# A change to a kernel

A Trainium2 kernel in raw Bass. Each change is traced through the code before it is run; then its result is given, and at the end why.

## The inputs

From the reference program:

~~~python
kernel_name = 'mk_adaln_attn_ffn_d1_seqx_r8_00fdb7'
~~~

The reference program's inputs, by name, type and shape:

~~~text
x: float32 [16, 128, 256]
itok_B_0_6: int32 [16]
itok_B_0_15: int32 [16]
L0_cond_W: float32 [256, 256]
L0_cond_A: float32 [8, 16, 256]
L0_cond_Bm: float32 [8, 256, 16]
L0_cond_scalings: float32 [8]
L0_attn_Wq: float32 [256, 256]
L0_attn_bq: float32 [256]
L0_attn_Wk: float32 [256, 256]
L0_attn_bk: float32 [256]
L0_attn_Wv: float32 [256, 256]
L0_attn_bv: float32 [256]
L0_attn_Wo: float32 [256, 256]
L0_attn_bo: float32 [256]
L0_cond2_W: float32 [16, 256, 256]
L0_cond2_b: float32 [16, 256]
L0_ffn_router_weight: float32 [16, 256]
L0_ffn_router_bias: float32 [16]
L0_ffn_gate_up_proj: float32 [16, 256, 512]
L0_ffn_gate_up_proj_bias: float32 [16, 512]
L0_ffn_down_proj: float32 [16, 256, 256]
L0_ffn_down_proj_bias: float32 [16, 256]
~~~

## The kernel

This version passes the check below. Parts that the changes do not touch are left out, as marked.

~~~python
import concourse.bass as bass
from concourse import mybir
from contextlib import ExitStack
F32 = mybir.dt.float32
BF16 = mybir.dt.bfloat16
I32 = mybir.dt.int32
U32 = mybir.dt.uint32
ALU = mybir.AluOpType
ACT = mybir.ActivationFunctionType
AX = mybir.AxisListType
B = 16
S = 128
H = 256
C = H // 128
NH = 16
HD = H // NH
G = 4
GH = NH // G
RANK = 16
E = 16
D = 256
TOPK = 4
ALPHA = 1.702
LIMIT = 7.0
ROWS = B * S
NT = ROWS * TOPK // 128 + E - 1
RT = ROWS // 128
PAIRS = (NT + 3) // 2
NX = 2 * PAIRS + 5
TCOLS = E * RT + 1
PADROWS = 128
def adaln_attn_moe(nc: bass.Bass, a, out):
    ctx = ExitStack()
    with ctx:
        def sb(name, shape, dt=F32):
            return ctx.enter_context(nc.sbuf_tensor(name, shape, dt))
        def ps(name, dt=F32):
            return ctx.enter_context(nc.psum_tensor(name, [128, 512], dt))
        def sem(name):
            return ctx.enter_context(nc.semaphore(name))
        x2_rows = nc.dram_tensor("x2_rows", [ROWS + PADROWS, H], F32, kind="Internal").ap()
        slot_table = nc.dram_tensor("slot_table", [128 * TCOLS, 2], I32, kind="Internal").ap()
        table_by_row = slot_table.rearrange("(p c) two -> p (c two)", c=TCOLS)
        ident = sb("ident", [128, 128])
        identb = sb("identb", [128, 128], BF16)
        causal = sb("causal", [128, GH * 128], BF16)
        tri = sb("tri", [128, 128], BF16)
        onesb = sb("onesb", [128, 128], BF16)
        iota_e = sb("iota_e", [128, E])
        ebase = sb("ebase", [128, E])
        iota_t = sb("iota_t", [1, NX])
        kmask = sb("kmask", [128, GH])
        idx = sb("idx", [1, 2 * B], I32)
        WT = sb("WT", [128, C, H])
        WqT = sb("WqT", [128, C, H])
        WkT = sb("WkT", [128, C, H])
        WvT = sb("WvT", [128, C, H])
        WoT = sb("WoT", [128, C, H])
        RWT = sb("RWT", [128, C, E])
        bq = sb("bq", [128, C])
        bk = sb("bk", [128, C])
        bv = sb("bv", [128, H])
        bo = sb("bo", [128, H])
        rbias = sb("rbias", [128, E])
        xT = [sb(f"xT{i}", [128, C, S]) for i in range(2)]
        AT = [sb(f"AT{i}", [128, C, RANK]) for i in range(2)]
        BT = [sb(f"BT{i}", [RANK, H]) for i in range(2)]
# ... lines 68 to 77 left out
        P = sb("P", [S, G, GH, S])
        nmax = sb("nmax", [S, G, GH])
        PT = [sb(f"PT{i}", [S, GH, S]) for i in range(2)]
# ... lines 81 to 98 left out
        slot_p = sb("slot_p", [S, TOPK], I32)
        slot_c = sb("slot_c", [S, TOPK], I32)
        slot_row = [sb(f"slot_row{i}", [S, TOPK], I32) for i in range(2)]
        pair = [sb(f"pair{i}", [S, TOPK, 2], I32) for i in range(2)]
        dtop = sb("dtop", [S, TOPK])
        etop = sb("etop", [S, TOPK])
        esum = sb("esum", [S, 1])
        einv = sb("einv", [S, 1])
        Wgu = sb("Wgu", [128, E * C * 2 * D])
        Wd = sb("Wd", [128, E * C * H])
        bgu = sb("bgu", [128, E * 2 * D])
        bd = sb("bd", [128, E * H])
        table = kM[:].rearrange("p c h t -> p (c h t)")[:, 0:TCOLS * 2].bitcast(I32)
        zrow = sb("zrow", [128, H])
        cnt = sb("cnt", [1, E], I32)
        ntile = sb("ntile", [1, E], I32)
        ntilef = sb("ntilef", [1, E])
        cum = sb("cum", [1, E])
        one_e = sb("one_e", [1, E])
        past = P[0:1].rearrange("p g h s -> p (g h s)")[:, 0:NX * E].rearrange("p (t e) -> p t e", e=E)
        t_e = sb("t_e", [1, NX])
        t_s = sb("t_s", [1, NX])
        t_r = sb("t_r", [1, NX])
        plan_e = sb("plan_e", [1, PAIRS * 4], I32)
        plan_c = sb("plan_c", [1, PAIRS * 4], I32)
        idg = [sb(f"idg{i}", [128, 2], I32) for i in range(2)]
        ids = [sb(f"ids{i}", [128, 2], I32) for i in range(2)]
        def halves(t):
            w = t[:].rearrange("p c n -> p (c n)")
            return [w[:, 0:H], w[:, H:2 * H]]
        xg = halves(WvT)
        xgT = halves(PT[0])
        gu = [P[:, 2 + i].rearrange("p h s -> p (h s)").rearrange("p (k d) -> p k d", k=2) for i in range(2)]
        hhT = halves(PT[1])
        hh = halves(W2[0])
        sg = halves(W2[1])
        yb = halves(WqT)
        yw = halves(WkT)
        bank = [ps(f"bank{i}") for i in range(8)]
        SC = bank[0:4]
        PB = bank[4:6]
        M = bank[6:8]
        GU = bank[0:2]
        XTB = bank[2:4]
        HTB = bank[4:6]
        YB = bank[6:8]
        s_const = sem("const_loaded")
        s_idx = sem("idx_loaded")
        s_early = [sem(f"early_loaded{i}") for i in range(2)]
        s_late = [sem(f"late_loaded{i}") for i in range(2)]
        s_experts = sem("experts_loaded")
        s_init = sem("init_done")
# ... lines 151 to 161 left out
        s_pad = sem("pad_rows_stored")
        s_passed = sem("waits_passed")
        s_cnt = sem("counts_ready")
        s_plan = sem("plan_steps")
        s_table = sem("table_loaded")
        s_gathered = [sem(f"rows_gathered{i}") for i in range(2)]
        s_added = sem("rows_added")
        names = ("idg_done ids_done xgT_ready xgT_done gu_ready gub_done gclip_done uclip_done sig_done glu_done "
                 "hh_done hhT_ready hhT_done y_ready yb_done yw_done").split()
        f = {n: sem(n) for n in names}
        def wait(eng, s, value):
            if not isinstance(value, int) or value > 0:
                eng.wait_ge(s, value)
        def stand_alone(eng, *waits):
            for s, v in waits:
                wait(eng, s, v)
            eng.sem_inc(s_passed, 1)
        def steps(eng, lo, hi, full_lo, full_hi, body):
            for t in range(lo, full_lo):
                body(t, t % 2, t // 2)
            with eng.Fori(0, (full_hi - full_lo) // 2) as j:
                for u in range(2):
                    body(j * 2 + (full_lo + u), (full_lo + u) % 2, j + (full_lo + u) // 2)
            for t in range(full_hi, hi):
                body(t, t % 2, t // 2)
# ... lines 187 to 191 left out
        def tile_steps(eng, engine, plan, top, last, hi, body):
            def pair_of(first, k, ts):
                v = numbers(eng, engine, plan, top, k)
                for u in ts:
                    body(first + u, u, k, v[u], v[2 + u])
            for k in range(3):
                pair_of(2 * k, k, (0, 1))
            with eng.Fori(0, (last - 6) // 2) as j:
                pair_of(j * 2 + 6, j + 3, (0, 1))
            for k in range(last // 2, (hi + 1) // 2):
                pair_of(2 * k, k, [u for u in (0, 1) if 2 * k + u < hi])
        def within(t, off, n=B):
            return not isinstance(t, int) or 0 <= t + off < n
        block = ctx.enter_context(nc.Block())
        CONSTS = ((ident, "ident"), (identb, "identb"), (causal, "causal"), (tri, "tri"), (onesb, "onesb"),
                  (iota_e, "iota_e"), (ebase, "ebase"), (iota_t, "iota_t"), (kmask, "kmask"), (WT, "WT"), (WqT, "WqT"),
                  (WkT, "WkT"), (WvT, "WvT"), (WoT, "WoT"), (RWT, "RWT"), (bq, "bq"), (bk, "bk"), (bv, "bv"),
                  (bo, "bo"), (rbias, "rbias"), (pair[0], "pair0"), (pair[1], "pair1"))
        @block.sync
        def _(sp):
            sp.dma_start(idx[:, :], a["idx"]).then_inc(s_idx, 16)
            for dst, name in CONSTS:
                src = a[name].partition_broadcast(128) if name in ("bv", "bo", "rbias") else a[name]
                sp.dma_start(dst[:], src).then_inc(s_const, 16)
            sp.wait_ge(s_idx, 16)
            def early(b, par, half):
                wait(sp, z["h_ready"], b - 1)
                ad = sp.value_load(idx[0:1, bass.ds(b, 1)], min_val=0, max_val=7)
                sp.dma_start(xT[par][:], a["xT"][bass.ds(b, 1)].rearrange("o p c t -> (o p) c t")).then_inc(s_early[par], 16)
                sp.dma_start(AT[par][:], a["AT"][bass.ds(ad, 1)].rearrange("o p c r -> (o p) c r")).then_inc(s_early[par], 16)
                sp.dma_start(BT[par][:], a["BT"][bass.ds(ad, 1)].rearrange("o r h -> (o r) h")).then_inc(s_early[par], 16)
                sp.dma_start(scal[par][:], a["scal"][bass.ds(ad, 1)].partition_broadcast(RANK)).then_inc(s_early[par], 16)
            def late(b, par, half):
                wait(sp, z["x2_done"], b - 1)
                wait(sp, z["xb_done"], b - 1)
                ex = sp.value_load(idx[0:1, bass.ds(b + B, 1)], min_val=0, max_val=E - 1)
                sp.dma_start(xrow[par][:], a["x"][bass.ds(b, 1)].rearrange("o t h -> (o t) h")).then_inc(s_late[par], 16)
                sp.dma_start(W2[par][:], a["W2"][bass.ds(ex, 1)].rearrange("o p c h -> (o p) c h")).then_inc(s_late[par], 16)
                sp.dma_start(b2[par][:], a["b2"][bass.ds(ex, 1)].rearrange("o h -> (o h)").partition_broadcast(S)).then_inc(s_late[par], 16)
            def store(b, par, half):
                wait(sp, z["x1_done"], b + 1)
                sp.dma_start(out[bass.ds(b * S, S)], x1[par][:]).then_inc(s_x1_stored[par], 16)
                wait(sp, z["x2_done"], b + 1)
                sp.dma_start(x2_rows[bass.ds(b * S, S)], x2[par][:]).then_inc(s_x2_stored[par], 16)
            early(0, 0, 0)
            early(1, 1, 0)
            late(0, 0, 0)
            sp.dma_start(table_by_row, a["table"]).then_inc(s_tinit, 16)
            sp.wait_ge(s_init, 1)
            sp.dma_start(x2_rows[ROWS:ROWS + PADROWS], zrow[:]).then_inc(s_pad, 16)
            sp.dma_start(out[ROWS:ROWS + PADROWS], zrow[:]).then_inc(s_pad, 16)
            def step(i, par, half):
                if within(i, 2):
                    early(i + 2, par, half + 1)
                if within(i, -1):
                    store(i - 1, 1 - par, half if par else half - 1)
                if within(i, 1):
                    late(i + 1, 1 - par, half + 1 if par else half)
                if isinstance(i, int) and i == 0:
                    for e in range(0, E, 4):
                        sp.dma_start(Wgu[:, e * C * 2 * D:(e + 4) * C * 2 * D],
                                     a["Wgu"][:, e * C * 2 * D:(e + 4) * C * 2 * D]).then_inc(s_experts, 16)
                        sp.dma_start(Wd[:, e * C * H:(e + 4) * C * H],
                                     a["Wd"][:, e * C * H:(e + 4) * C * H]).then_inc(s_experts, 16)
                    sp.dma_start(bgu[:], a["bgu"].partition_broadcast(128)).then_inc(s_experts, 16)
                    sp.dma_start(bd[:], a["bd"].partition_broadcast(128)).then_inc(s_experts, 16)
            steps(sp, 0, B + 1, 1, 13, step)
            for par in range(2):
                sp.wait_ge(s_scattered[par], 16 * TOPK * (B // 2))
            sp.dma_start(table[:, :], table_by_row).then_inc(s_table, 16)
            sp.wait_ge(s_added, 16 * NT)
        @block.gpsimd
        def _(pool):
            pool.memset(zrow[:], 0.0).then_inc(s_init, 1)
            pool.wait_ge(s_const, 16 * len(CONSTS))
            def residual(b, par, half):
                wait(pool, s_late[par], (half + 1) * 48)
                wait(pool, z["x1_done"], b)
                pool.tensor_tensor(out=xb[:], in0=xrow[par][:], in1=bo[:], op=ALU.add).then_inc(z["xb_done"], 1)
            def mask_k(b):
                wait(pool, z["k_done"], b + 1)
# ... lines 273 to 285 left out
            def step(i, par, half):
                if within(i, -1):
                    residual(i - 1, 1 - par, half if par else half - 1)
                if within(i, -2):
                    scatter(i - 2, par)
                if within(i, 1):
                    mask_k(i + 1)
# ... lines 293 to 311 left out
            def keep(t, par, c):
                wait(pool, s_added, (t - 1) * 16)
                pool.tensor_copy(ids[par][:], table[:, bass.ds(c * 2, 2)]).then_inc(f["ids_done"], 1)
# ... lines 315 to 317 left out
            def tstep(t, par, half, c_keep, c_gather):
                if within(t, -3, NT):
                    add(t - 3, 1 - par)
                if within(t, -2, NT):
                    keep(t - 2, par, c_keep)
                if within(t, 3, NT):
                    gather(t + 3, 1 - par, half + 2 if par else half + 1, c_gather)
            tile_steps(pool, mybir.EngineType.Pool, plan_c, TCOLS - 1, NT - 3, NT + 3, tstep)
        @block.tensor
        def _(pe):
            pe.wait_ge(s_const, 16 * len(CONSTS))
            def t_o(b):
                wait(pe, z["norm_done"], b * G + G)
                wait(pe, z["lg_done"], b)
                of = o[:].rearrange("q h d -> q (h d)")
                for c in range(C):
                    m = pe.transpose(M[0][:, c * S:(c + 1) * S], of[:, c * 128:(c + 1) * 128], ident[:])
                m.then_inc(z["oT_ready"], 1)
# ... lines 336 to 342 left out
            def t_x1T(b, par):
                wait(pe, z["x1_done"], b + 1)
                wait(pe, z["xa_done"], b + 1)
                for c in range(C):
                    m = pe.transpose(M[0][:, c * S:(c + 1) * S], x1[par][:, c * 128:(c + 1) * 128], ident[:])
                m.then_inc(z["x1T_ready"], 1)
# ... lines 349 to 387 left out
            def p_qk(b, w, ready):
                for k in range(C):
                    for c in range(C):
                        m = pe.matmul(M[1][:, k * S:(k + 1) * S], w[:, c, k * 128:(k + 1) * 128], hT[:, c, :],
                                      start=(c == 0), stop=(c == C - 1))
                m.then_inc(z[ready], 1)
# ... lines 394 to 412 left out
            def pv(b, g, par):
                wait(pe, z["pt_done"], b * G + (g + 1))
                wait(pe, z["v_done"], b + 1)
                for n in range(GH):
                    m = pe.matmul(PB[g % 2][:, n * (HD + 1):(n + 1) * (HD + 1)], PT[g % 2][:, n, :],
                                  vaug[par][:, g * GH + n, :], start=True, stop=True)
                m.then_inc(z["pv_ready"], 1)
            def step(i, par, half):
# ... lines 421 to 441 left out
                    t_x1T(i - 1, q)
                if attn:
                    pv(i, 0, par)
                if proj:
                    wait(pe, z["h_done"], i + 2)
                    p_qk(i + 1, WqT, "q_ready")
                if attn:
# ... lines 449 to 472 left out
            pe.wait_ge(z["selsum_done"], B + 1)
            pe.wait_ge(z["rank_done"], B)
            pe.matmul(M[1][:, 0:E], onesb[:], selsum[:], start=True, stop=True).then_inc(s_cnt, 1)
            pe.wait_ge(s_experts, 16 * 10)
            pe.wait_ge(s_plan, PLAN)
            def xt(t, par, half):
                wait(pe, s_gathered[par], (half + 1) * 16)
                wait(pe, f["xgT_done"], t - 1)
                for c in range(C):
                    m = pe.transpose(XTB[par][:, c * 128:(c + 1) * 128], xg[par][:, c * 128:(c + 1) * 128], ident[:])
                m.then_inc(f["xgT_ready"], 1)
            def gate_up(t, par, e):
                wait(pe, f["xgT_done"], t + 1)
                wait(pe, f["gub_done"], t - 1)
                for c in range(C):
                    m = pe.matmul(GU[par][:], xgT[par][:, c * 128:(c + 1) * 128], Wgu[:, bass.ds(e * (C * 2 * D) + c * 2 * D, 2 * D)],
                                  start=(c == 0), stop=(c == C - 1))
                m.then_inc(f["gu_ready"], 1)
            def ht(t, par):
                wait(pe, f["hh_done"], t + 1)
                wait(pe, f["hhT_done"], t - 1)
                for c in range(C):
                    m = pe.transpose(HTB[par][:, c * 128:(c + 1) * 128], hh[par][:, c * 128:(c + 1) * 128], ident[:])
                m.then_inc(f["hhT_ready"], 1)
            def down(t, par, e):
                wait(pe, f["hhT_done"], t + 1)
                wait(pe, f["yb_done"], t - 1)
                for c in range(C):
                    m = pe.matmul(YB[par][:, 0:H], hhT[par][:, c * 128:(c + 1) * 128], Wd[:, bass.ds(e * (C * H) + c * H, H)],
                                  start=(c == 0), stop=(c == C - 1))
                m.then_inc(f["y_ready"], 1)
            xt(0, 0, 0)
            def tstep(t, par, half, e_down, e_up):
                if within(t, -2, NT):
                    ht(t - 2, par)
                if within(t, 0, NT):
                    gate_up(t, par, e_up)
                if within(t, 1, NT):
                    xt(t + 1, 1 - par, half + 1 if par else half)
                if within(t, -2, NT):
                    down(t - 2, par, e_down)
            tile_steps(pe, mybir.EngineType.PE, plan_e, E - 1, NT - 1, NT + 2, tstep)
        @block.scalar
        def _(act):
            act.wait_ge(s_const, 16 * len(CONSTS))
            def evac(dst, src, ready, done, b, free, free_count):
                wait(act, z[ready], b + 1)
                wait(act, z[free], free_count)
                act.activation(dst, src, ACT.Copy).then_inc(z[done], 1)
            def exps(b, g):
                wait(act, z["sub_done"], b * G + (g + 1))
                p = P[:, g].rearrange("q h t -> q (h t)")
                act.activation(p, p, ACT.Exp).then_inc(z["exp_done"], 1)
# ... lines 526 to 535 left out
            def two(t):
                return t[:].rearrange("p c t -> p (c t)")
            def step(i, par, half):
                attn, proj, tail = within(i, 0), within(i, 1), within(i, -1)
                if attn:
                    exps(i, 0)
                if tail:
                    evac(two(oT), M[0][:, 0:C * S], "oT_ready", "oT_done", i - 1, "x1_ready", i - 1)
                if attn:
                    exps(i, 1)
                    exps(i, 2)
                    pt(i, 0)
                if proj:
                    evac(two(hT), M[1][:, 0:C * S], "h_ready", "h_done", i + 1, "v_ready", i + 1)
                if tail:
                    evac(two(x1T), M[0][:, 0:C * S], "x1T_ready", "x1T_done", i - 1, "x2_ready", i - 1)
                if attn:
                    exps(i, 3)
                if proj:
                    wait(act, z["scores_ready"], (i + 1) * G)
                    biased(qT, bq, "q_ready", "q_done", i + 1)
                if attn:
                    pt(i, 1)
                if tail:
                    evac(two(x2T), M[0][:, 0:C * S], "x2T_ready", "x2T_done", i - 1, "lg_ready", i - 1)
                if proj:
                    wait(act, z["km_done"], (i + 1) * C)
                    biased(kT, bk, "k_ready", "k_done", i + 1)
                if attn:
                    pt(i, 2)
                    pt(i, 3)
                if tail:
                    wait(act, z["dtop_done"], i)
                    wait(act, z["pair_done"], i - 1)
                    act.activation(etop[:], dtop[:], ACT.Exp).then_inc(z["etop_done"], 1)
            steps(act, -1, B + 1, 3, B - 1, step)
            def xt_out(t, par):
                wait(act, f["xgT_ready"], t + 1)
                wait(act, f["gu_ready"], t - 1)
                act.activation(xgT[par], XTB[par][:, 0:C * 128], ACT.Copy).then_inc(f["xgT_done"], 1)
            def tstep(t, par, half):
                if within(t, -2, NT):
                    wait(act, f["hhT_ready"], t - 1)
                    wait(act, f["y_ready"], t - 3)
                    act.activation(hhT[par], HTB[par][:, 0:C * 128], ACT.Copy).then_inc(f["hhT_done"], 1)
                if within(t, 1, NT):
                    xt_out(t + 1, 1 - par)
                if within(t, 0, NT):
                    wait(act, f["gclip_done"], t + 1)
                    wait(act, f["hh_done"], t - 1)
                    act.activation(sg[par][:], gu[par][:, 0, :], ACT.Sigmoid, scale=ALPHA).then_inc(f["sig_done"], 1)
                if within(t, -2, NT):
                    wait(act, f["yb_done"], t - 1)
                    wait(act, f["ids_done"], t - 1)
                    wait(act, s_added, (t - 3) * 16)
                    act.activation(yw[par][:], yb[par][:], ACT.Copy, scale=ids[par][:, 1:2].bitcast(F32))\
                        .then_inc(f["yw_done"], 1)
# ... lines 593 to 595 left out
        def _(dve):
            dve.memset(selsum[:], 0.0).then_inc(z["selsum_done"], 1)
            for i in range(2):
                last = dve.memset(vaug[i][:, :, HD:HD + 1], 1.0)
            dve.wait_ge(s_const, 16 * len(CONSTS))
            def heads(ap):
                return ap.rearrange("q (h d) -> q h d", h=NH)
            def softmax(b, g):
                wait(dve, z["scores_ready"], b * G + (g + 1))
                sc = SC[g][:].rearrange("q (h t) -> q h t", h=GH)
                dve.tensor_reduce(out=nmax[:, g], in_=sc, axis=AX.X, op=ALU.max, negate=True).then_inc(z["max_done"], 1)
                wait(dve, z["max_done"], b * G + (g + 1))
                wait(dve, z["pt_ready"], (b - 1) * G + (g + 1))
                dve.tensor_tensor(out=P[:, g], in0=sc, in1=nmax[:, g].unsqueeze(2).broadcast_to([S, GH, S]), op=ALU.add)\
                    .then_inc(z["sub_done"], 1)
            def norm(b, g):
                wait(dve, z["pv_ready"], b * G + (g + 1))
                pvo = PB[g % 2][:, 0:GH * (HD + 1)].rearrange("q (n d) -> q n d", d=HD + 1)
                dve.reciprocal(rsum[:, g % 2, :], pvo[:, :, HD]).then_inc(z["rsum_done"], 1)
                wait(dve, z["rsum_done"], b * G + (g + 1))
                wait(dve, z["oT_ready"], b)
                dve.tensor_tensor(out=o[:, g * GH:(g + 1) * GH, :], in0=pvo[:, :, 0:HD],
                                  in1=rsum[:, g % 2, :].unsqueeze(2).broadcast_to([S, GH, HD]), op=ALU.mult)\
                    .then_inc(z["norm_done"], 1)
# ... lines 620 to 637 left out
            def v_out(b, par):
                wait(dve, z["v_ready"], b + 1)
                wait(dve, z["pv_ready"], (b - 1) * G)
                dve.tensor_tensor(out=vaug[par][:, :, 0:HD], in0=heads(M[1][:, 0:H]), in1=heads(bv[:]), op=ALU.add)\
                    .then_inc(z["v_done"], 1)
            def choose(b):
                wait(dve, z["lg_ready"], b + 1)
                dve.tensor_tensor(out=lg[:], in0=M[0][:, 0:E], in1=rbias[:], op=ALU.add).then_inc(z["lg_done"], 1)
                stand_alone(dve, (z["lg_done"], b + 1), (z["etop_done"], b))
                dve.max(out=top8[:], in_=lg[:]).then_inc(z["top_done"], 1)
                stand_alone(dve, (z["top_done"], b + 1))
                dve.max_index(out=topi[:], in_max=top8[:], in_values=lg[:]).then_inc(z["topi_done"], 1)
                dve.tensor_scalar(out=dtop[:], in0=top8[:, 0:TOPK], scalar1=top8[:, 0:1], scalar2=None, op0=ALU.subtract)\
                    .then_inc(z["dtop_done"], 1)
                wait(dve, z["topi_done"], b + 1)
                dve.tensor_copy(topf[:], topi[:, 0:TOPK]).then_inc(z["topf_done"], 1)
                wait(dve, z["topf_done"], b + 1)
                dve.tensor_tensor(out=onehot[:], in0=topf[:].unsqueeze(2).broadcast_to([S, TOPK, E]),
                                  in1=iota_e[:].unsqueeze(1).broadcast_to([S, TOPK, E]), op=ALU.is_equal)\
                    .then_inc(z["onehot_done"], 1)
                wait(dve, z["onehot_done"], b + 1)
                wait(dve, z["rank_ready"], b)
                with nc.allow_low_precision(reason="ones and zeros"):
                    dve.tensor_reduce(out=sel[:], in_=onehot[:].rearrange("p j e -> p e j"), axis=AX.X, op=ALU.add)\
                        .then_inc(z["sel_done"], 1)
# ... lines 663 to 692 left out
            def step(i, par, half):
                attn, proj, tail = within(i, 0), within(i, 1), within(i, -1)
                q, qh = 1 - par, (half + 1 if par else half)
                th = half if par else half - 1
                if within(i, -2):
                    ranked(i - 2)
                if attn:
                    softmax(i, 1)
                    softmax(i, 2)
                if tail:
                    x1_out(i - 1, q, th)
                if proj:
                    xa_out(i + 1, q, qh)
                if attn:
                    softmax(i, 3)
                if within(i, -2):
                    place(i - 2, par, half - 1)
                if attn:
                    norm(i, 0)
                if tail:
                    x2_out(i - 1, q, th)
                if attn:
                    norm(i, 1)
                if tail:
                    choose(i - 1)
                if proj:
                    v_out(i + 1, q)
                if attn:
                    norm(i, 2)
                if proj:
                    softmax(i + 1, 0)
                if attn:
                    norm(i, 3)
            steps(dve, -1, B + 2, 5, B - 1, step)
            dve.wait_ge(s_cnt, 1)
            n = [0]
            def then(m):
                m.then_inc(s_plan, 1)
                n[0] += 1
                dve.wait_ge(s_plan, n[0])
            def tiles_of(ap):
                return ap.unsqueeze(1).broadcast_to([1, NX, E])
            then(dve.memset(one_e[:], 1.0))
            then(dve.tensor_scalar(out=cnt[:], in0=M[1][0:1, 0:E], scalar1=127.0, scalar2=None, op0=ALU.add))
            then(dve.tensor_scalar(out=ntile[:], in0=cnt[:], scalar1=7, scalar2=None, op0=ALU.arith_shift_right))
            then(dve.tensor_copy(ntilef[:], ntile[:]))
            then(dve.tensor_tensor_scan(out=cum[:], data0=one_e[:], data1=ntilef[:], initial=0.0, op0=ALU.mult, op1=ALU.add))
            then(dve.tensor_tensor(out=past, in0=iota_t[:].unsqueeze(2).broadcast_to([1, NX, E]), in1=tiles_of(cum[:]),
                                   op=ALU.is_ge))
            then(dve.tensor_reduce(out=t_e[:], in_=past, axis=AX.X, op=ALU.add))
            then(dve.tensor_tensor(out=past, in0=past, in1=tiles_of(ntilef[:]), op=ALU.mult))
            then(dve.tensor_reduce(out=t_s[:], in_=past, axis=AX.X, op=ALU.add))
            then(dve.scalar_tensor_tensor(out=t_r[:], in0=t_e[:], scalar=float(RT), in1=iota_t[:], op0=ALU.mult, op1=ALU.add))
            then(dve.tensor_tensor(out=t_r[:], in0=t_r[:], in1=t_s[:], op=ALU.subtract))
            for plan, src, top, later in ((plan_c, t_r, TCOLS - 1, 5), (plan_e, t_e, E - 1, 2)):
                rows = plan[:].rearrange("p (k four) -> p k four", four=4)
                for at, first in ((0, 0), (2, later)):
                    pairs = src[:, first:first + 2 * PAIRS].rearrange("p (k two) -> p k two", two=2)
                    then(dve.tensor_scalar(out=rows[:, :, at:at + 2], in0=pairs, scalar1=float(top), scalar2=0.0,
                                           op0=ALU.min, op1=ALU.max))
            assert n[0] == PLAN
            dve.wait_ge(s_experts, 16 * 10)
            def tstep(t, par, half, e_down, e_up):
                if within(t, 0, NT):
                    wait(dve, f["gu_ready"], t + 1)
                    g2 = gu[par][:].rearrange("p k d -> p (k d)")
                    dve.tensor_tensor(out=g2, in0=GU[par][:], in1=bgu[:, bass.ds(e_up * (2 * D), 2 * D)], op=ALU.add)\
                        .then_inc(f["gub_done"], 1)
                    wait(dve, f["gub_done"], t + 1)
                    dve.tensor_scalar(out=gu[par][:, 0, :], in0=gu[par][:, 0, :], scalar1=LIMIT, scalar2=None, op0=ALU.min)\
                        .then_inc(f["gclip_done"], 1)
                    dve.tensor_scalar(out=gu[par][:, 1, :], in0=gu[par][:, 1, :], scalar1=LIMIT, scalar2=-LIMIT,
                                      op0=ALU.min, op1=ALU.max).then_inc(f["uclip_done"], 1)
                if within(t, -2, NT):
                    wait(dve, f["y_ready"], t - 1)
                    wait(dve, f["yw_done"], t - 3)
                    dve.tensor_tensor(out=yb[par][:], in0=YB[par][:, 0:H], in1=bd[:, bass.ds(e_down * H, H)], op=ALU.add)\
                        .then_inc(f["yb_done"], 1)
                if within(t, 0, NT):
                    wait(dve, f["sig_done"], t + 1)
                    dve.tensor_tensor(out=sg[par][:], in0=sg[par][:], in1=gu[par][:, 0, :], op=ALU.mult)\
                        .then_inc(f["glu_done"], 1)
                    wait(dve, f["glu_done"], t + 1)
                    wait(dve, f["uclip_done"], t + 1)
                    wait(dve, f["hhT_ready"], t - 1)
                    dve.scalar_tensor_tensor(out=hh[par][:], in0=gu[par][:, 1, :], scalar=1.0, in1=sg[par][:],
                                             op0=ALU.add, op1=ALU.mult).then_inc(f["hh_done"], 1)
            tile_steps(dve, mybir.EngineType.DVE, plan_e, E - 1, NT - 1, NT + 2, tstep)
FIRST_C = (4, 5, 8)
PLAN = 15
def kernel(**inputs):
    import numpy as np
    import ml_dtypes
# ... lines 786 to 788 left out
    bf = ml_dtypes.bfloat16
    def chunked(w):
        return w.reshape(-1, 128, w.shape[-1]).transpose(1, 0, 2)
    def apart(w):
        return np.concatenate([w[..., ::2], w[..., 1::2]], -1)
    p = np.arange(128)
    q, k = p[:, None], p[None, :]
    mask = np.where(k <= q, 0.0, -2.0 ** 100)
    table = np.zeros((128, TCOLS, 2), np.int32)
    table[:, :, 0] = ROWS + q
    pair = np.zeros((2, 128, TOPK, 2), np.int32)
    pair[:, :, :, 0] = (p[:, None] + 128 * np.arange(2)[:, None, None] - 2 * S)
    arrays = {
# ... lines 802 to 811 left out
        "WkT": chunked(v["L0_attn_Wk"].T),
        "WvT": chunked(v["L0_attn_Wv"].T),
        "WoT": chunked(v["L0_attn_Wo"].T),
        "RWT": chunked(v["L0_ffn_router_weight"].T),
        "bq": v["L0_attn_bq"].reshape(C, 128).T,
        "bk": v["L0_attn_bk"].reshape(C, 128).T,
        "bv": v["L0_attn_bv"],
        "bo": v["L0_attn_bo"],
        "rbias": v["L0_ffn_router_bias"],
        "Wgu": apart(v["L0_ffn_gate_up_proj"]).reshape(E, C, 128, 2 * D).transpose(2, 0, 1, 3).reshape(128, -1),
        "Wd": v["L0_ffn_down_proj"].reshape(E, C, 128, H).transpose(2, 0, 1, 3).reshape(128, -1),
        "bgu": apart(v["L0_ffn_gate_up_proj_bias"]).reshape(-1),
        "bd": v["L0_ffn_down_proj_bias"].reshape(-1),
        "ident": np.eye(128, dtype=np.float32),
        "identb": np.eye(128).astype(bf),
        "causal": np.tile(mask, (1, GH)).astype(bf),
        "tri": (q < k).astype(bf),
        "onesb": np.ones((128, 128), bf),
        "iota_e": np.tile(np.arange(E, dtype=np.float32), (128, 1)),
        "ebase": np.tile(np.arange(E, dtype=np.float32) * ROWS, (128, 1)),
        "iota_t": (np.arange(NX, dtype=np.float32) - 2).reshape(1, NX),
        "kmask": ((p[:, None] % 64) // HD == np.arange(GH)).astype(np.float32) / np.float32(HD ** 0.5),
        "table": table.reshape(128, -1),
        "pair0": pair[0],
        "pair1": pair[1],
    }
    nc = bacc.Bacc("TRN2", target_bir_lowering=False, num_devices=1)
    feeds, aps = {}, {}
    for name, arr in arrays.items():
        arr = np.ascontiguousarray(arr)
        feeds[f"in_{name}"] = arr
        aps[name] = nc.dram_tensor(f"in_{name}", arr.shape, mybir.dt.from_np(arr.dtype), kind="ExternalInput").ap()
    out = nc.dram_tensor("out_rows", (ROWS + PADROWS, H), F32, kind="ExternalOutput").ap()
# ... lines 845 to 848 left out
~~~

## The check

Each version is built for the chip and then run in the instruction-level simulator with its race detector on. The run must end, and the outputs must be finite and agree with the reference within bounds. A version can fail by a data race, a semaphore race, a deadlock, NaN or inf, wrong values, a read of memory that it has not written, or a refusal by the build. The simulator fills memory that was never written with NaN and refuses most reads of bytes that still belong to an earlier tile.

## Change 1, to the kernel above

~~~diff
--- before.py
+++ after.py
@@ -25,6 +25,8 @@
 ROWS = B * S
 NT = ROWS * TOPK // 128 + E - 1
 RT = ROWS // 128
+WE = C * 2 * D + C * H
+BE = 2 * D + H
 PAIRS = (NT + 3) // 2
 NX = 2 * PAIRS + 5
 TCOLS = E * RT + 1
@@ -41,27 +43,34 @@
         x2_rows = nc.dram_tensor("x2_rows", [ROWS + PADROWS, H], F32, kind="Internal").ap()
         slot_table = nc.dram_tensor("slot_table", [128 * TCOLS, 2], I32, kind="Internal").ap()
         table_by_row = slot_table.rearrange("(p c) two -> p (c two)", c=TCOLS)
-        ident = sb("ident", [128, 128])
-        identb = sb("identb", [128, 128], BF16)
-        causal = sb("causal", [128, GH * 128], BF16)
-        tri = sb("tri", [128, 128], BF16)
-        onesb = sb("onesb", [128, 128], BF16)
-        iota_e = sb("iota_e", [128, E])
-        ebase = sb("ebase", [128, E])
-        iota_t = sb("iota_t", [1, NX])
-        kmask = sb("kmask", [128, GH])
+        small = sb("small", [128, 128 + 2 * E + GH + 2 * C + C * E + 1])
+        at = [0]
+        def part(width):
+            at[0] += width
+            return small[:, at[0] - width:at[0]]
+        ident = part(128)
+        iota_e = part(E)
+        ebase = part(E)
+        kmask = part(GH)
+        bq = part(C)
+        bk = part(C)
+        RWT = part(C * E).rearrange("p (c e) -> p c e", e=E)
+        tile_id = part(1)
+        patterns = sb("patterns", [128, (GH + 3) * 128], BF16)
+        identb = patterns[:, 0:128]
+        causal = patterns[:, 128:(GH + 1) * 128]
+        tri = patterns[:, (GH + 1) * 128:(GH + 2) * 128]
+        onesb = patterns[:, (GH + 2) * 128:(GH + 3) * 128]
+        biases = sb("biases", [128, 2 * H + E])
+        bv = biases[:, 0:H]
+        bo = biases[:, H:2 * H]
+        rbias = biases[:, 2 * H:2 * H + E]
         idx = sb("idx", [1, 2 * B], I32)
         WT = sb("WT", [128, C, H])
         WqT = sb("WqT", [128, C, H])
         WkT = sb("WkT", [128, C, H])
         WvT = sb("WvT", [128, C, H])
         WoT = sb("WoT", [128, C, H])
-        RWT = sb("RWT", [128, C, E])
-        bq = sb("bq", [128, C])
-        bk = sb("bk", [128, C])
-        bv = sb("bv", [128, H])
-        bo = sb("bo", [128, H])
-        rbias = sb("rbias", [128, E])
         xT = [sb(f"xT{i}", [128, C, S]) for i in range(2)]
         AT = [sb(f"AT{i}", [128, C, RANK]) for i in range(2)]
         BT = [sb(f"BT{i}", [RANK, H]) for i in range(2)]
@@ -99,26 +108,26 @@
         slot_p = sb("slot_p", [S, TOPK], I32)
         slot_c = sb("slot_c", [S, TOPK], I32)
         slot_row = [sb(f"slot_row{i}", [S, TOPK], I32) for i in range(2)]
-        pair = [sb(f"pair{i}", [S, TOPK, 2], I32) for i in range(2)]
+        pairs = sb("pairs", [S, 2 * TOPK * 2], I32)
+        pair = [pairs[:, i * 2 * TOPK:(i + 1) * 2 * TOPK].rearrange("p (j two) -> p j two", two=2) for i in range(2)]
         dtop = sb("dtop", [S, TOPK])
         etop = sb("etop", [S, TOPK])
         esum = sb("esum", [S, 1])
         einv = sb("einv", [S, 1])
-        Wgu = sb("Wgu", [128, E * C * 2 * D])
-        Wd = sb("Wd", [128, E * C * H])
-        bgu = sb("bgu", [128, E * 2 * D])
-        bd = sb("bd", [128, E * H])
+        We = sb("We", [128, E * WE])
+        be = sb("be", [128, E * BE])
         table = kM[:].rearrange("p c h t -> p (c h t)")[:, 0:TCOLS * 2].bitcast(I32)
         zrow = sb("zrow", [128, H])
-        cnt = sb("cnt", [1, E], I32)
-        ntile = sb("ntile", [1, E], I32)
-        ntilef = sb("ntilef", [1, E])
-        cum = sb("cum", [1, E])
-        one_e = sb("one_e", [1, E])
-        past = P[0:1].rearrange("p g h s -> p (g h s)")[:, 0:NX * E].rearrange("p (t e) -> p t e", e=E)
-        t_e = sb("t_e", [1, NX])
-        t_s = sb("t_s", [1, NX])
-        t_r = sb("t_r", [1, NX])
+        cnt = sb("cnt", [128, E], I32)
+        ntile = sb("ntile", [128, E], I32)
+        ntilef = sb("ntilef", [128, E])
+        cum = sb("cum", [128, E])
+        one_e = sb("one_e", [128, E])
+        past = sb("past", [128, E])
+        t_e = sb("t_e", [128, 1])
+        t_s = sb("t_s", [128, 1])
+        t_r = sb("t_r", [128, 1])
+        tile_of = sb("tile_of", [128, 2])
         plan_e = sb("plan_e", [1, PAIRS * 4], I32)
         plan_c = sb("plan_c", [1, PAIRS * 4], I32)
         idg = [sb(f"idg{i}", [128, 2], I32) for i in range(2)]
@@ -142,7 +151,9 @@
         XTB = bank[2:4]
         HTB = bank[4:6]
         YB = bank[6:8]
-        s_const = sem("const_loaded")
+        s_first = sem("first_constants_loaded")
+        s_qkv = sem("projection_constants_loaded")
+        s_rest = sem("other_constants_loaded")
         s_idx = sem("idx_loaded")
         s_early = [sem(f"early_loaded{i}") for i in range(2)]
         s_late = [sem(f"late_loaded{i}") for i in range(2)]
@@ -163,6 +174,7 @@
         s_passed = sem("waits_passed")
         s_cnt = sem("counts_ready")
         s_plan = sem("plan_steps")
+        s_planrow = sem("plan_on_one_row")
         s_table = sem("table_loaded")
         s_gathered = [sem(f"rows_gathered{i}") for i in range(2)]
         s_added = sem("rows_added")
@@ -203,16 +215,11 @@
         def within(t, off, n=B):
             return not isinstance(t, int) or 0 <= t + off < n
         block = ctx.enter_context(nc.Block())
-        CONSTS = ((ident, "ident"), (identb, "identb"), (causal, "causal"), (tri, "tri"), (onesb, "onesb"),
-                  (iota_e, "iota_e"), (ebase, "ebase"), (iota_t, "iota_t"), (kmask, "kmask"), (WT, "WT"), (WqT, "WqT"),
-                  (WkT, "WkT"), (WvT, "WvT"), (WoT, "WoT"), (RWT, "RWT"), (bq, "bq"), (bk, "bk"), (bv, "bv"),
-                  (bo, "bo"), (rbias, "rbias"), (pair[0], "pair0"), (pair[1], "pair1"))
         @block.sync
         def _(sp):
             sp.dma_start(idx[:, :], a["idx"]).then_inc(s_idx, 16)
-            for dst, name in CONSTS:
-                src = a[name].partition_broadcast(128) if name in ("bv", "bo", "rbias") else a[name]
-                sp.dma_start(dst[:], src).then_inc(s_const, 16)
+            sp.dma_start(WT[:], a["WT"]).then_inc(s_first, 16)
+            sp.dma_start(small[:], a["small"]).then_inc(s_first, 16)
             sp.wait_ge(s_idx, 16)
             def early(b, par, half):
                 wait(sp, z["h_ready"], b - 1)
@@ -233,28 +240,33 @@
                 sp.dma_start(out[bass.ds(b * S, S)], x1[par][:]).then_inc(s_x1_stored[par], 16)
                 wait(sp, z["x2_done"], b + 1)
                 sp.dma_start(x2_rows[bass.ds(b * S, S)], x2[par][:]).then_inc(s_x2_stored[par], 16)
+            def expert(e):
+                sp.dma_start(We[:, bass.ds(e * WE, WE)], a["experts"][bass.ds(e, 1)].rearrange("o p w -> (o p) w"))\
+                    .then_inc(s_experts, 16)
+                sp.dma_start(be[:, bass.ds(e * BE, BE)],
+                             a["expert_biases"][bass.ds(e, 1)].rearrange("o w -> (o w)").partition_broadcast(128))\
+                    .then_inc(s_experts, 16)
             early(0, 0, 0)
+            for dst, name in ((WqT, "WqT"), (WkT, "WkT"), (patterns, "patterns"), (WvT, "WvT")):
+                sp.dma_start(dst[:], a[name]).then_inc(s_qkv, 16)
+            sp.dma_start(biases[:], a["biases"].partition_broadcast(128)).then_inc(s_qkv, 16)
             early(1, 1, 0)
+            sp.dma_start(WoT[:], a["WoT"]).then_inc(s_rest, 16)
+            sp.dma_start(pairs[:], a["pairs"]).then_inc(s_rest, 16)
             late(0, 0, 0)
             sp.dma_start(table_by_row, a["table"]).then_inc(s_tinit, 16)
-            sp.wait_ge(s_init, 1)
+            sp.wait_ge(s_init, 2)
             sp.dma_start(x2_rows[ROWS:ROWS + PADROWS], zrow[:]).then_inc(s_pad, 16)
             sp.dma_start(out[ROWS:ROWS + PADROWS], zrow[:]).then_inc(s_pad, 16)
             def step(i, par, half):
                 if within(i, 2):
                     early(i + 2, par, half + 1)
+                if within(i, 0, E):
+                    expert(i)
                 if within(i, -1):
                     store(i - 1, 1 - par, half if par else half - 1)
                 if within(i, 1):
                     late(i + 1, 1 - par, half + 1 if par else half)
-                if isinstance(i, int) and i == 0:
-                    for e in range(0, E, 4):
-                        sp.dma_start(Wgu[:, e * C * 2 * D:(e + 4) * C * 2 * D],
-                                     a["Wgu"][:, e * C * 2 * D:(e + 4) * C * 2 * D]).then_inc(s_experts, 16)
-                        sp.dma_start(Wd[:, e * C * H:(e + 4) * C * H],
-                                     a["Wd"][:, e * C * H:(e + 4) * C * H]).then_inc(s_experts, 16)
-                    sp.dma_start(bgu[:], a["bgu"].partition_broadcast(128)).then_inc(s_experts, 16)
-                    sp.dma_start(bd[:], a["bd"].partition_broadcast(128)).then_inc(s_experts, 16)
             steps(sp, 0, B + 1, 1, 13, step)
             for par in range(2):
                 sp.wait_ge(s_scattered[par], 16 * TOPK * (B // 2))
@@ -263,7 +275,8 @@
         @block.gpsimd
         def _(pool):
             pool.memset(zrow[:], 0.0).then_inc(s_init, 1)
-            pool.wait_ge(s_const, 16 * len(CONSTS))
+            pool.wait_ge(s_first, 32)
+            pool.wait_ge(s_qkv, 80)
             def residual(b, par, half):
                 wait(pool, s_late[par], (half + 1) * 48)
                 wait(pool, z["x1_done"], b)
@@ -325,7 +338,7 @@
             tile_steps(pool, mybir.EngineType.Pool, plan_c, TCOLS - 1, NT - 3, NT + 3, tstep)
         @block.tensor
         def _(pe):
-            pe.wait_ge(s_const, 16 * len(CONSTS))
+            pe.wait_ge(s_first, 32)
             def t_o(b):
                 wait(pe, z["norm_done"], b * G + G)
                 wait(pe, z["lg_done"], b)
@@ -442,6 +455,9 @@
                     t_x1T(i - 1, q)
                 if attn:
                     pv(i, 0, par)
+                if isinstance(i, int) and i == -1:
+                    pe.wait_ge(s_qkv, 80)
+                    pe.wait_ge(s_rest, 32)
                 if proj:
                     wait(pe, z["h_done"], i + 2)
                     p_qk(i + 1, WqT, "q_ready")
@@ -473,7 +489,11 @@
             pe.wait_ge(z["selsum_done"], B + 1)
             pe.wait_ge(z["rank_done"], B)
             pe.matmul(M[1][:, 0:E], onesb[:], selsum[:], start=True, stop=True).then_inc(s_cnt, 1)
-            pe.wait_ge(s_experts, 16 * 10)
+            pe.wait_ge(s_plan, PLAN_TILES)
+            for k in range(2):
+                m = pe.matmul(M[0][0:1, k * 128:(k + 1) * 128], tile_of[:, k:k + 1], ident[:], start=True, stop=True)
+            m.then_inc(s_planrow, 1)
+            pe.wait_ge(s_experts, 16 * 2 * E)
             pe.wait_ge(s_plan, PLAN)
             def xt(t, par, half):
                 wait(pe, s_gathered[par], (half + 1) * 16)
@@ -485,7 +505,7 @@
                 wait(pe, f["xgT_done"], t + 1)
                 wait(pe, f["gub_done"], t - 1)
                 for c in range(C):
-                    m = pe.matmul(GU[par][:], xgT[par][:, c * 128:(c + 1) * 128], Wgu[:, bass.ds(e * (C * 2 * D) + c * 2 * D, 2 * D)],
+                    m = pe.matmul(GU[par][:], xgT[par][:, c * 128:(c + 1) * 128], We[:, bass.ds(e * WE + c * 2 * D, 2 * D)],
                                   start=(c == 0), stop=(c == C - 1))
                 m.then_inc(f["gu_ready"], 1)
             def ht(t, par):
@@ -498,7 +518,7 @@
                 wait(pe, f["hhT_done"], t + 1)
                 wait(pe, f["yb_done"], t - 1)
                 for c in range(C):
-                    m = pe.matmul(YB[par][:, 0:H], hhT[par][:, c * 128:(c + 1) * 128], Wd[:, bass.ds(e * (C * H) + c * H, H)],
+                    m = pe.matmul(YB[par][:, 0:H], hhT[par][:, c * 128:(c + 1) * 128], We[:, bass.ds(e * WE + (C * 2 * D + c * H), H)],
                                   start=(c == 0), stop=(c == C - 1))
                 m.then_inc(f["y_ready"], 1)
             xt(0, 0, 0)
@@ -514,7 +534,7 @@
             tile_steps(pe, mybir.EngineType.PE, plan_e, E - 1, NT - 1, NT + 2, tstep)
         @block.scalar
         def _(act):
-            act.wait_ge(s_const, 16 * len(CONSTS))
+            act.wait_ge(s_first, 32)
             def evac(dst, src, ready, done, b, free, free_count):
                 wait(act, z[ready], b + 1)
                 wait(act, z[free], free_count)
@@ -597,7 +617,8 @@
             dve.memset(selsum[:], 0.0).then_inc(z["selsum_done"], 1)
             for i in range(2):
                 last = dve.memset(vaug[i][:, :, HD:HD + 1], 1.0)
-            dve.wait_ge(s_const, 16 * len(CONSTS))
+            dve.memset(one_e[:], 1.0).then_inc(s_init, 1)
+            dve.wait_ge(s_first, 32)
             def heads(ap):
                 return ap.rearrange("q (h d) -> q h d", h=NH)
             def softmax(b, g):
@@ -715,6 +736,9 @@
                     norm(i, 1)
                 if tail:
                     choose(i - 1)
+                if isinstance(i, int) and i == -1:
+                    dve.wait_ge(s_qkv, 80)
+                    dve.wait_ge(s_rest, 32)
                 if proj:
                     v_out(i + 1, q)
                 if attn:
@@ -730,33 +754,35 @@
                 m.then_inc(s_plan, 1)
                 n[0] += 1
                 dve.wait_ge(s_plan, n[0])
-            def tiles_of(ap):
-                return ap.unsqueeze(1).broadcast_to([1, NX, E])
-            then(dve.memset(one_e[:], 1.0))
-            then(dve.tensor_scalar(out=cnt[:], in0=M[1][0:1, 0:E], scalar1=127.0, scalar2=None, op0=ALU.add))
+            then(dve.tensor_scalar(out=cnt[:], in0=M[1][:, 0:E], scalar1=127.0, scalar2=None, op0=ALU.add))
             then(dve.tensor_scalar(out=ntile[:], in0=cnt[:], scalar1=7, scalar2=None, op0=ALU.arith_shift_right))
             then(dve.tensor_copy(ntilef[:], ntile[:]))
             then(dve.tensor_tensor_scan(out=cum[:], data0=one_e[:], data1=ntilef[:], initial=0.0, op0=ALU.mult, op1=ALU.add))
-            then(dve.tensor_tensor(out=past, in0=iota_t[:].unsqueeze(2).broadcast_to([1, NX, E]), in1=tiles_of(cum[:]),
-                                   op=ALU.is_ge))
-            then(dve.tensor_reduce(out=t_e[:], in_=past, axis=AX.X, op=ALU.add))
-            then(dve.tensor_tensor(out=past, in0=past, in1=tiles_of(ntilef[:]), op=ALU.mult))
-            then(dve.tensor_reduce(out=t_s[:], in_=past, axis=AX.X, op=ALU.add))
-            then(dve.scalar_tensor_tensor(out=t_r[:], in0=t_e[:], scalar=float(RT), in1=iota_t[:], op0=ALU.mult, op1=ALU.add))
+            then(dve.tensor_scalar(out=past[:], in0=cum[:], scalar1=tile_id[:, 0:1], scalar2=None, op0=ALU.is_le))
+            then(dve.tensor_reduce(out=t_e[:], in_=past[:], axis=AX.X, op=ALU.add))
+            then(dve.tensor_tensor(out=past[:], in0=past[:], in1=ntilef[:], op=ALU.mult))
+            then(dve.tensor_reduce(out=t_s[:], in_=past[:], axis=AX.X, op=ALU.add))
+            then(dve.scalar_tensor_tensor(out=t_r[:], in0=t_e[:], scalar=float(RT), in1=tile_id, op0=ALU.mult, op1=ALU.add))
             then(dve.tensor_tensor(out=t_r[:], in0=t_r[:], in1=t_s[:], op=ALU.subtract))
-            for plan, src, top, later in ((plan_c, t_r, TCOLS - 1, 5), (plan_e, t_e, E - 1, 2)):
+            then(dve.tensor_scalar(out=tile_of[:, 0:1], in0=t_e[:], scalar1=float(E - 1), scalar2=0.0, op0=ALU.min, op1=ALU.max))
+            then(dve.tensor_scalar(out=tile_of[:, 1:2], in0=t_r[:], scalar1=float(TCOLS - 1), scalar2=0.0,
+                                   op0=ALU.min, op1=ALU.max))
+            assert n[0] == PLAN_TILES
+            dve.wait_ge(s_planrow, 1)
+            for plan, row, later in ((plan_c, M[0][0:1, 128:256], 5), (plan_e, M[0][0:1, 0:128], 2)):
                 rows = plan[:].rearrange("p (k four) -> p k four", four=4)
                 for at, first in ((0, 0), (2, later)):
-                    pairs = src[:, first:first + 2 * PAIRS].rearrange("p (k two) -> p k two", two=2)
-                    then(dve.tensor_scalar(out=rows[:, :, at:at + 2], in0=pairs, scalar1=float(top), scalar2=0.0,
-                                           op0=ALU.min, op1=ALU.max))
+                    dve.tensor_copy(rows[:, :, at:at + 2],
+                                    row[:, first:first + 2 * PAIRS].rearrange("p (k two) -> p k two", two=2))\
+                        .then_inc(s_plan, 1)
+                    n[0] += 1
             assert n[0] == PLAN
-            dve.wait_ge(s_experts, 16 * 10)
+            dve.wait_ge(s_experts, 16 * 2 * E)
             def tstep(t, par, half, e_down, e_up):
                 if within(t, 0, NT):
                     wait(dve, f["gu_ready"], t + 1)
                     g2 = gu[par][:].rearrange("p k d -> p (k d)")
-                    dve.tensor_tensor(out=g2, in0=GU[par][:], in1=bgu[:, bass.ds(e_up * (2 * D), 2 * D)], op=ALU.add)\
+                    dve.tensor_tensor(out=g2, in0=GU[par][:], in1=be[:, bass.ds(e_up * BE, 2 * D)], op=ALU.add)\
                         .then_inc(f["gub_done"], 1)
                     wait(dve, f["gub_done"], t + 1)
                     dve.tensor_scalar(out=gu[par][:, 0, :], in0=gu[par][:, 0, :], scalar1=LIMIT, scalar2=None, op0=ALU.min)\
@@ -766,7 +792,7 @@
                 if within(t, -2, NT):
                     wait(dve, f["y_ready"], t - 1)
                     wait(dve, f["yw_done"], t - 3)
-                    dve.tensor_tensor(out=yb[par][:], in0=YB[par][:, 0:H], in1=bd[:, bass.ds(e_down * H, H)], op=ALU.add)\
+                    dve.tensor_tensor(out=yb[par][:], in0=YB[par][:, 0:H], in1=be[:, bass.ds(e_down * BE + 2 * D, H)], op=ALU.add)\
                         .then_inc(f["yb_done"], 1)
                 if within(t, 0, NT):
                     wait(dve, f["sig_done"], t + 1)
@@ -779,7 +805,8 @@
                                              op0=ALU.add, op1=ALU.mult).then_inc(f["hh_done"], 1)
             tile_steps(dve, mybir.EngineType.DVE, plan_e, E - 1, NT - 1, NT + 2, tstep)
 FIRST_C = (4, 5, 8)
-PLAN = 15
+PLAN_TILES = 12
+PLAN = 16
 def kernel(**inputs):
     import numpy as np
     import ml_dtypes
@@ -789,6 +816,8 @@
     bf = ml_dtypes.bfloat16
     def chunked(w):
         return w.reshape(-1, 128, w.shape[-1]).transpose(1, 0, 2)
+    def chunks_aside(w):
+        return w.reshape(E, -1, 128, w.shape[-1]).transpose(0, 2, 1, 3).reshape(E, 128, -1)
     def apart(w):
         return np.concatenate([w[..., ::2], w[..., 1::2]], -1)
     p = np.arange(128)
@@ -812,28 +841,21 @@
         "WkT": chunked(v["L0_attn_Wk"].T),
         "WvT": chunked(v["L0_attn_Wv"].T),
         "WoT": chunked(v["L0_attn_Wo"].T),
-        "RWT": chunked(v["L0_ffn_router_weight"].T),
-        "bq": v["L0_attn_bq"].reshape(C, 128).T,
-        "bk": v["L0_attn_bk"].reshape(C, 128).T,
-        "bv": v["L0_attn_bv"],
-        "bo": v["L0_attn_bo"],
-        "rbias": v["L0_ffn_router_bias"],
-        "Wgu": apart(v["L0_ffn_gate_up_proj"]).reshape(E, C, 128, 2 * D).transpose(2, 0, 1, 3).reshape(128, -1),
-        "Wd": v["L0_ffn_down_proj"].reshape(E, C, 128, H).transpose(2, 0, 1, 3).reshape(128, -1),
-        "bgu": apart(v["L0_ffn_gate_up_proj_bias"]).reshape(-1),
-        "bd": v["L0_ffn_down_proj_bias"].reshape(-1),
-        "ident": np.eye(128, dtype=np.float32),
-        "identb": np.eye(128).astype(bf),
-        "causal": np.tile(mask, (1, GH)).astype(bf),
-        "tri": (q < k).astype(bf),
-        "onesb": np.ones((128, 128), bf),
-        "iota_e": np.tile(np.arange(E, dtype=np.float32), (128, 1)),
-        "ebase": np.tile(np.arange(E, dtype=np.float32) * ROWS, (128, 1)),
-        "iota_t": (np.arange(NX, dtype=np.float32) - 2).reshape(1, NX),
-        "kmask": ((p[:, None] % 64) // HD == np.arange(GH)).astype(np.float32) / np.float32(HD ** 0.5),
+        "biases": np.concatenate([v["L0_attn_bv"], v["L0_attn_bo"], v["L0_ffn_router_bias"]]),
+        "experts": np.concatenate([chunks_aside(apart(v["L0_ffn_gate_up_proj"])), chunks_aside(v["L0_ffn_down_proj"])], -1),
+        "expert_biases": np.concatenate([apart(v["L0_ffn_gate_up_proj_bias"]), v["L0_ffn_down_proj_bias"]], -1),
+        "small": np.concatenate([
+            np.eye(128, dtype=np.float32),
+            np.tile(np.arange(E, dtype=np.float32), (128, 1)),
+            np.tile(np.arange(E, dtype=np.float32) * ROWS, (128, 1)),
+            ((p[:, None] % 64) // HD == np.arange(GH)).astype(np.float32) / np.float32(HD ** 0.5),
+            v["L0_attn_bq"].reshape(C, 128).T,
+            v["L0_attn_bk"].reshape(C, 128).T,
+            chunked(v["L0_ffn_router_weight"].T).reshape(128, -1),
+            p[:, None].astype(np.float32) - 2], -1),
+        "patterns": np.concatenate([np.eye(128), np.tile(mask, (1, GH)), q < k, np.ones((128, 128))], -1).astype(bf),
         "table": table.reshape(128, -1),
-        "pair0": pair[0],
-        "pair1": pair[1],
+        "pairs": np.concatenate([pair[0].reshape(128, -1), pair[1].reshape(128, -1)], -1),
     }
     nc = bacc.Bacc("TRN2", target_bir_lowering=False, num_devices=1)
     feeds, aps = {}, {}
~~~

### Trace

1. Hunks in diff order.
 - Constants: `WE` = 2·512 + 2·256 = 1536 and `BE` = 768 are added.
 - SBUF: `small`, `patterns` and `biases` replace single constant tiles; `pairs` holds both `pair` views.
 - SBUF: `We` and `be` replace `Wgu`, `Wd`, `bgu`, `bd`. The tiles of the plan's computation, `cnt` to `t_r`, grow to 128 partitions, `past` leaves `P`, and `tile_of` is new.
 - Semaphores: `s_first`, `s_qkv`, `s_rest` replace `s_const`; `s_planrow` is new.
 - SP: loads are reordered, `expert(e)` runs per step, and the `s_init` wait becomes 2.
 - Pool, PE, ACT, DVE: start waits change; PE and DVE get a wait at `i == -1`.
 - PE: two matmuls into `M[0]` (bank 6), new `s_experts` counts, new offsets into `We`.
 - DVE: the `one_e` memset moves to the front, the plan is computed across partitions, and four `tensor_copy` instructions produce `plan_c` and `plan_e`.
 - Host: `PLAN_TILES = 12`, `PLAN = 16`, packed arrays.

2. Do the packed widths agree? `small` is 128 + 32 + 4 + 4 + 32 + 1 = 201 columns. The parts go ident, iota_e, ebase, kmask, bq, bk, RWT, tile_id, and the host concatenates in the same order. `patterns` is 128 + 512 + 128 + 128 = 896 = 7·128. `biases` is 256 + 256 + 16 = 528. Every slice meets its own data. All pieces of `small` are float32, so its dtype stays F32.

3. Are the expert offsets right? `chunks_aside` turns [16, 256, 512] into [16, 128, 1024], and the down weights into [16, 128, 512]; joined, that is 1536. `gate_up` reads `e * WE + c * 2 * D`, and `down` reads `e * WE + (C * 2 * D + c * H)`, ending at 1536 for c = 1. The bias reads at `e_up * BE` and `e_down * BE + 2 * D` match the host concatenation.

4. Does `s_experts` reach its waits? `steps(sp, 0, B + 1, 1, 13, step)` runs i = 0, then 1..12 in the loop, then 13..16. `within(i, 0, E)` admits 0..15. Sixteen trips of two DMAs give 32·16 = 512 = `16 * 2 * E`. The waits ask for the full total, so no partial completion can meet them early.

5. Can a constant be read before it lands? `s_first` receives 2·16 = 32. `s_qkv` receives four loads plus biases, 5·16 = 80. `s_rest` receives 2·16 = 32. PE and DVE wait for 80 and 32 at i = -1, before `p_qk` and `v_out`. ACT's `bq` and `bk` lie in `small`, covered by its `s_first` 32. Pool's `bo` is covered by 80. `scatter`, `place`, `xa_out` and parts of `step` are left out. On the printed lines the first uses follow the waits.

6. Could SP stall at `sp.wait_ge(s_init, 2)`? The two increments come from Pool's `zrow` memset and DVE's `one_e` memset. Both sit before those engines' waits, and the total is exactly 2, so neither can be replaced by another increment. `early(1, 1, 0)` waits for `h_ready` at 0, which `wait` skips. No cycle forms.

7. Is `one_e` complete when the scan reads it? SP passes `s_init` 2 before `late(1)`, whose data feeds the work DVE later waits upon through Pool and `xb_done`; the scan comes after `s_cnt`. This chain partly crosses left-out lines, but the printed part gives no fault.

8. Plan arithmetic. `onesb` as stationary gives the same counts on all 128 output partitions, so `M[1][:, 0:E]` is fully written. `cum is_le tile_id` equals the old `iota_t is_ge cum`. `tile_id` is p − 2, and 128 rows cover NX = 2·41 + 5 = 87. The `then` calls are cnt, ntile, ntilef, cum, past, t_e, past, t_s, t_r, t_r, tile_of, tile_of: 12. Four copies bring 16. Both asserts hold.

9. The new matmuls. `tile_of[:, k:k+1]` against `ident` gives a [1, 128] row holding that column, in `M[0][0:1, k*128:(k+1)*128]`. Does the second `start=True` harm the first row? The Trainium skill's page on PSUM says the flag clears the bits over the bank and leaves data; the first result is a finished group, so it survives. DVE reads bank 6 only after `s_planrow` 1. `down` later reuses the bank as `YB[0]`, after PE's `pe.wait_ge(s_plan, PLAN)`. Slices reach 5 + 82 = 87 of 128, in bounds. No bank conflict arises here.

10. Who orders the four copies before the reads of `plan_c` and `plan_e`? Before, each was `then(dve.tensor_scalar(out=rows[...], ...))`, and `then` ends with `dve.wait_ge(s_plan, n[0])`. DVE thus waited for 15 before going on. Now each is a bare `dve.tensor_copy(rows[:, :, at:at + 2], ...)` with `.then_inc(s_plan, 1)` and `n[0] += 1`. The last explicit DVE wait on `s_plan` is for 12.

11. PE has its own wait for 16. What does DVE have? After the copies come `assert n[0] == PLAN`, which acts only in Python, then `dve.wait_ge(s_experts, 16 * 2 * E)`, then `tile_steps(dve, mybir.EngineType.DVE, plan_e, ...)`. Its first act is `numbers(eng, engine, plan, top, 0)` on `plan_e`, which yields `v[0..3]` for the offsets in `be`. The body of `numbers` is left out, but its arguments and use show that it takes values from the plan.

12. Does the expert wait close that gap? Its 512 are raised by SP's DMAs, issued without reference to the plan copies; they may have all landed long before. So DVE can pass it with `s_plan` at 12..15. `f["gu_ready"]` would order through PE's wait for 16, but it stands inside `body`, after `numbers`.

13. Does queue order close it? The Trainium skill's VectorE page warns that its drain does not make a same-engine read-after-write safe and that a semaphore is needed. Its PSUM page adds that the sequencer waits only for dispatch, not completion, of earlier engine instructions. A register load of `plan_e[0, 0:4]` can run while the copies to columns 0–1 and 2–3 of each group are in flight. The two copies to `plan_e` are the last compute instructions before the read, and only the expert wait of step 12 stands between.

14. The other steps close. The missing wait leaves DVE's writes of `plan_e` and DVE's own read of it unordered: a forecast of a data race, which the detector should report before any wrong index matters. The reservation is a wait inside the unseen `numbers`; PE's separate wait before `tile_steps` makes that unlikely.

Verdict before the run: it fails with a data race (chance of passing: 14 in 100).

### Result

The version read memory that it had not written, or went out of bounds.

~~~text
RuntimeError: Attempt to read data for sbuf tensor plan_e (id: 82) accessed memory that's uninitialized
~~~

## Trying a fix

Steps 10 to 13 found the fault. The message's `plan_e` is the tile of step 11's DVE read, stopped as uninitialized rather than as step 14's race; id 82 only identifies the tensor. DVE needs a wait for all 16 steps before `tile_steps`, since `numbers` is left out.

~~~diff
--- before.py
+++ after.py
@@ -778,4 +778,5 @@
                     n[0] += 1
             assert n[0] == PLAN
+            dve.wait_ge(s_plan, PLAN)
             dve.wait_ge(s_experts, 16 * 2 * E)
             def tstep(t, par, half, e_down, e_up):
~~~

Twelve `then` steps and four copies make exactly 16, so the wait ends and holds back DVE's first read of `plan_e` until every copy has completed. It cannot deadlock: the copies need only `s_planrow`, which PE raises after 12 steps. PE already waits for 16, and Pool likely does in left-out lines. The remaining risk is a second fault hidden by the early stop, in the expert phase or Pool's unseen wait. Chance of passing: 88 in 100.

The patched version passed the check.

The run confirms that the one added wait is enough for the check; the patched version was not run on a chip. It cures the fault and gives up no part of the change: DVE only waits for its own copies, the last two of which its read needs. "Pool likely does in left-out lines" is a guess the pass does not prove. The printed code shows no other place to mend.

## Why change 1 failed

The deciding rule comes from the PSUM page: the sequencer waits only until earlier engine instructions are dispatched, not completed. Before the change each plan write went through `then`, whose last wait was for 15, so DVE's read came after all of them.

A chip could be harmed too, by the same dispatch rule: DVE could take a stale expert index and add wrong biases from `be`. Not run.

The trace in hindsight. Steps 10 to 13 found the missing wait; the false step is 14, which called the outcome "a data race, which the detector should report before any wrong index matters". It assumed that the race report comes first and did not ask what the overtaken bytes hold.

The printed code answers that. `plan_e = sb("plan_e", [1, PAIRS * 4], I32)` is its own tile, no printed load or memset fills it, and its sole printed writes are the two late copies. The early read therefore meets unwritten memory, which the check lists as a failure of its own. Step 13 came close, with copies still "in flight", but drew only the ordering conclusion. The message names no engine and the body of `numbers` is left out, but PE already waits for 16, and the added wait on DVE alone removes the report.

The counts hold on recounting: 12 `then` calls, 16 in all, 512 for the experts, 87 columns.

To carry over. When a helper that waits after every write is replaced by bare increments, check that every engine that reads the result, the writing engine included, first waits for a count that covers the writes it reads, or, for the writing engine's own reads, that an explicit drain stands between. If those are the buffer's first writes, the early read may be reported as uninitialized memory rather than as a race.
